# Moving start-up loads, weight sums and fill work off the critical path of a four-layer conv/attention kernel

A Trainium2 kernel in Tile, reviewed for correctness before it was run.

## The reference

~~~python
import numpy as np
import jax
import jax.numpy as jnp
def _softmax(x, axis=-1):
    return jax.nn.softmax(x, axis=axis)
def _gelu(x):
    return jax.nn.gelu(x, approximate=True)
def _silu(x):
    return jax.nn.silu(x)
def _sigmoid(x):
    return jax.nn.sigmoid(x)
def _layernorm(x, axis=-1, eps=1e-5):
    m = jnp.mean(x, axis=axis, keepdims=True)
    v = jnp.var(x, axis=axis, keepdims=True)
    return (x - m) / jnp.sqrt(v + eps)
def _scatter_add(tgt, idx, src, axis=0):
    return tgt.at[idx].add(src)
def _segment_sum(src, seg, n):
    return jax.ops.segment_sum(src, seg, n)
kernel_name = 'mk_conv_seq_d4_conv_nchw512_3b5af4'
def setup_inputs(seed: int = 0):
    np.random.seed(seed)
    _w = jnp.asarray
    def _rec_inputs():
        import jax
        import jax.numpy as jnp
        _gk = jax.random.key(seed)
        x = -0.0002928 + 1 * jax.random.normal(jax.random.fold_in(_gk, 1), (8, 512, 32, 32), jnp.float32)
        return x
    x = _rec_inputs()
    def _L0_conv_setup():
        import jax, jax.numpy as jnp
        import numpy as np
        B, C, H, W = (8, 512, 32, 32)
        MID = 64
        BN_EPS = 1e-05
        def conv1x1(x, Wt, b):
            return jnp.einsum('bchw,oc->bohw', x, Wt) + b[None, :, None, None]
        def batchnorm(x, gamma, beta):
            mu = jnp.mean(x, axis=(0, 2, 3), keepdims=True)
            var = jnp.var(x, axis=(0, 2, 3), keepdims=True)
            xn = (x - mu) * jax.lax.rsqrt(var + BN_EPS)
            return xn * gamma[None, :, None, None] + beta[None, :, None, None]
        key = jax.random.key(seed)
        ks = jax.random.split(key, 8)
        scale = 1.0 / np.sqrt(C)
        x = jax.random.normal(ks[0], (B, C, H, W), dtype=jnp.float32)
        Wf = jax.random.normal(ks[1], (MID, C), dtype=jnp.float32) * scale
        Wg = jax.random.normal(ks[2], (MID, C), dtype=jnp.float32) * scale
        Wh = jax.random.normal(ks[3], (MID, C), dtype=jnp.float32) * scale
        Wv = jax.random.normal(ks[4], (C, MID), dtype=jnp.float32) * (1.0 / np.sqrt(MID))
        return {'x': x, 'Wf': Wf, 'bf': jnp.zeros((MID,), jnp.float32), 'gamma_f': jnp.ones((MID,), jnp.float32), 'beta_f': jnp.zeros((MID,), jnp.float32), 'Wg': Wg, 'bg': jnp.zeros((MID,), jnp.float32), 'gamma_g': jnp.ones((MID,), jnp.float32), 'beta_g': jnp.zeros((MID,), jnp.float32), 'Wh': Wh, 'bh': jnp.zeros((MID,), jnp.float32), 'Wv': Wv, 'bv': jnp.zeros((C,), jnp.float32)}
    _L0_conv_all = _L0_conv_setup()
    _L0_conv_in = {k: v for k, v in _L0_conv_all.items() if k in ('Wf', 'bf', 'gamma_f', 'beta_f', 'Wg', 'bg', 'gamma_g', 'beta_g', 'Wh', 'bh', 'Wv', 'bv', )}
    del _L0_conv_all
    def _L1_conv_setup():
        import jax, jax.numpy as jnp
        import numpy as np
        EPS = 1e-05
        NUM_GROUPS = 32
        def _group_norm(x, gamma, beta):
            B, C, H, W = x.shape
            g = NUM_GROUPS
            xg = x.reshape(B, g, C // g, H * W)
            mu = jnp.mean(xg, axis=(2, 3), keepdims=True)
            var = jnp.mean(jnp.square(xg - mu), axis=(2, 3), keepdims=True)
            h = (xg - mu) * jax.lax.rsqrt(var + EPS)
            h = h.reshape(B, C, H, W)
            return h * gamma[None, :, None, None] + beta[None, :, None, None]
        key = jax.random.key(seed)
        B, C, H, W = (16, 512, 32, 32)
        ks = jax.random.split(key, 5)
        s = 1.0 / np.sqrt(C)
        return {'x': jax.random.normal(ks[0], (B, C, H, W), jnp.float32), 'gamma': jnp.ones((C,), jnp.float32), 'beta': jnp.zeros((C,), jnp.float32), 'wq': jax.random.normal(ks[1], (C, C), jnp.float32) * s, 'bq': jnp.zeros((C,), jnp.float32), 'wk': jax.random.normal(ks[2], (C, C), jnp.float32) * s, 'bk': jnp.zeros((C,), jnp.float32), 'wv': jax.random.normal(ks[3], (C, C), jnp.float32) * s, 'bv': jnp.zeros((C,), jnp.float32), 'wp': jax.random.normal(ks[4], (C, C), jnp.float32) * s, 'bp': jnp.zeros((C,), jnp.float32)}
    _L1_conv_all = _L1_conv_setup()
    _L1_conv_in = {k: v for k, v in _L1_conv_all.items() if k in ('gamma', 'beta', 'wq', 'bq', 'wk', 'bk', 'wv', 'bv', 'wp', 'bp', )}
    del _L1_conv_all
    def _L2_conv_setup():
        import jax, jax.numpy as jnp
        import numpy as np
        N, C_IN, H, W = (8, 512, 56, 56)
        CH = 128
        SCALE = CH ** (-0.5)
        BN_EPS = 1e-05
        key = jax.random.key(seed)
        ks = jax.random.split(key, 6)
        x = jax.random.normal(ks[0], (N, C_IN, H, W), dtype=jnp.float32)
        W_w = jax.random.normal(ks[1], (3 * CH, C_IN), dtype=jnp.float32) * (2.0 / C_IN) ** 0.5
        W_b = jnp.zeros((3 * CH,), dtype=jnp.float32)
        Z_w = jax.random.normal(ks[2], (C_IN, CH), dtype=jnp.float32) * (2.0 / CH) ** 0.5
        bn_gamma = jax.random.normal(ks[3], (C_IN,), dtype=jnp.float32) * 0.1
        bn_beta = jnp.zeros((C_IN,), dtype=jnp.float32)
        bn_mean = jnp.zeros((C_IN,), dtype=jnp.float32)
        bn_var = jnp.ones((C_IN,), dtype=jnp.float32)
        return {'x': x, 'W_w': W_w, 'W_b': W_b, 'Z_w': Z_w, 'bn_gamma': bn_gamma, 'bn_beta': bn_beta, 'bn_mean': bn_mean, 'bn_var': bn_var}
    _L2_conv_all = _L2_conv_setup()
    _L2_conv_in = {k: v for k, v in _L2_conv_all.items() if k in ('W_w', 'W_b', 'Z_w', 'bn_gamma', 'bn_beta', 'bn_mean', 'bn_var', )}
    del _L2_conv_all
    def _L3_conv_setup():
        import jax, jax.numpy as jnp
        import numpy as np
        BN_EPS = 1e-05
        key = jax.random.key(seed)
        ks = jax.random.split(key, 8)
        B, C, H, W_ = (64, 512, 28, 28)
        return {'x': jax.random.normal(ks[0], (B, C, H, W_), dtype=jnp.float32), 'rsign_bias': 0.1 * jax.random.normal(ks[1], (C,), dtype=jnp.float32), 'W': jax.random.normal(ks[2], (C, C), dtype=jnp.float32) * 0.05, 'bn_gamma': jnp.ones((C,), dtype=jnp.float32), 'bn_beta': jnp.zeros((C,), dtype=jnp.float32), 'bn_mean': 0.1 * jax.random.normal(ks[3], (C,), dtype=jnp.float32), 'bn_var': jax.random.uniform(ks[4], (C,), dtype=jnp.float32, minval=0.5, maxval=1.5), 'pr_slope': jax.random.uniform(ks[5], (C,), dtype=jnp.float32, minval=0.1, maxval=0.35), 'pr_shift': 0.1 * jax.random.normal(ks[6], (C,), dtype=jnp.float32), 'pr_bias': 0.1 * jax.random.normal(ks[7], (C,), dtype=jnp.float32)}
    _L3_conv_all = _L3_conv_setup()
    _L3_conv_in = {k: v for k, v in _L3_conv_all.items() if k in ('rsign_bias', 'W', 'bn_gamma', 'bn_beta', 'bn_mean', 'bn_var', 'pr_slope', 'pr_shift', 'pr_bias', )}
    del _L3_conv_all
    return {
        "x": x,
        "L0_conv_Wf": _L0_conv_in["Wf"],
        "L0_conv_bf": _L0_conv_in["bf"],
        "L0_conv_gamma_f": _L0_conv_in["gamma_f"],
        "L0_conv_beta_f": _L0_conv_in["beta_f"],
        "L0_conv_Wg": _L0_conv_in["Wg"],
        "L0_conv_bg": _L0_conv_in["bg"],
        "L0_conv_gamma_g": _L0_conv_in["gamma_g"],
        "L0_conv_beta_g": _L0_conv_in["beta_g"],
        "L0_conv_Wh": _L0_conv_in["Wh"],
        "L0_conv_bh": _L0_conv_in["bh"],
        "L0_conv_Wv": _L0_conv_in["Wv"],
        "L0_conv_bv": _L0_conv_in["bv"],
        "L1_conv_gamma": _L1_conv_in["gamma"],
        "L1_conv_beta": _L1_conv_in["beta"],
        "L1_conv_wq": _L1_conv_in["wq"],
        "L1_conv_bq": _L1_conv_in["bq"],
        "L1_conv_wk": _L1_conv_in["wk"],
        "L1_conv_bk": _L1_conv_in["bk"],
        "L1_conv_wv": _L1_conv_in["wv"],
        "L1_conv_bv": _L1_conv_in["bv"],
        "L1_conv_wp": _L1_conv_in["wp"],
        "L1_conv_bp": _L1_conv_in["bp"],
        "L2_conv_W_w": _L2_conv_in["W_w"],
        "L2_conv_W_b": _L2_conv_in["W_b"],
        "L2_conv_Z_w": _L2_conv_in["Z_w"],
        "L2_conv_bn_gamma": _L2_conv_in["bn_gamma"],
        "L2_conv_bn_beta": _L2_conv_in["bn_beta"],
        "L2_conv_bn_mean": _L2_conv_in["bn_mean"],
        "L2_conv_bn_var": _L2_conv_in["bn_var"],
        "L3_conv_rsign_bias": _L3_conv_in["rsign_bias"],
        "L3_conv_W": _L3_conv_in["W"],
        "L3_conv_bn_gamma": _L3_conv_in["bn_gamma"],
        "L3_conv_bn_beta": _L3_conv_in["bn_beta"],
        "L3_conv_bn_mean": _L3_conv_in["bn_mean"],
        "L3_conv_bn_var": _L3_conv_in["bn_var"],
        "L3_conv_pr_slope": _L3_conv_in["pr_slope"],
        "L3_conv_pr_shift": _L3_conv_in["pr_shift"],
        "L3_conv_pr_bias": _L3_conv_in["pr_bias"],
    }
def reference(x, L0_conv_Wf, L0_conv_bf, L0_conv_gamma_f, L0_conv_beta_f, L0_conv_Wg, L0_conv_bg, L0_conv_gamma_g, L0_conv_beta_g, L0_conv_Wh, L0_conv_bh, L0_conv_Wv, L0_conv_bv, L1_conv_gamma, L1_conv_beta, L1_conv_wq, L1_conv_bq, L1_conv_wk, L1_conv_bk, L1_conv_wv, L1_conv_bv, L1_conv_wp, L1_conv_bp, L2_conv_W_w, L2_conv_W_b, L2_conv_Z_w, L2_conv_bn_gamma, L2_conv_bn_beta, L2_conv_bn_mean, L2_conv_bn_var, L3_conv_rsign_bias, L3_conv_W, L3_conv_bn_gamma, L3_conv_bn_beta, L3_conv_bn_mean, L3_conv_bn_var, L3_conv_pr_slope, L3_conv_pr_shift, L3_conv_pr_bias):
    import jax
    import jax.numpy as jnp
    def _L0_conv_ref(x, Wf, bf, gamma_f, beta_f, Wg, bg, gamma_g, beta_g, Wh, bh, Wv, bv):
        import jax, jax.numpy as jnp
        import numpy as np
        B, C, H, W = (8, 512, 32, 32)
        MID = 64
        BN_EPS = 1e-05
        def conv1x1(x, Wt, b):
            return jnp.einsum('bchw,oc->bohw', x, Wt) + b[None, :, None, None]
        def batchnorm(x, gamma, beta):
            mu = jnp.mean(x, axis=(0, 2, 3), keepdims=True)
            var = jnp.var(x, axis=(0, 2, 3), keepdims=True)
            xn = (x - mu) * jax.lax.rsqrt(var + BN_EPS)
            return xn * gamma[None, :, None, None] + beta[None, :, None, None]
        b, c, h, w = x.shape
        hw = h * w
        f_x = jax.nn.relu(batchnorm(conv1x1(x, Wf, bf), gamma_f, beta_f)).reshape(b, MID, hw)
        g_x = jax.nn.relu(batchnorm(conv1x1(x, Wg, bg), gamma_g, beta_g)).reshape(b, MID, hw)
        h_x = conv1x1(x, Wh, bh).reshape(b, MID, hw)
        z = jnp.einsum('bcn,bcm->bnm', f_x, g_x)
        S = jnp.linalg.svd(z, compute_uv=False)
        sigma = S[:, 0][:, None, None]
        attn = z / sigma
        z2 = jnp.einsum('bnm,bcm->bcn', attn, h_x).reshape(b, MID, h, w)
        return conv1x1(z2, Wv, bv) + x
    def _L1_conv_ref(x, gamma, beta, wq, bq, wk, bk, wv, bv, wp, bp):
        import jax, jax.numpy as jnp
        import numpy as np
        EPS = 1e-05
        NUM_GROUPS = 32
        def _group_norm(x, gamma, beta):
            B, C, H, W = x.shape
            g = NUM_GROUPS
            xg = x.reshape(B, g, C // g, H * W)
            mu = jnp.mean(xg, axis=(2, 3), keepdims=True)
            var = jnp.mean(jnp.square(xg - mu), axis=(2, 3), keepdims=True)
            h = (xg - mu) * jax.lax.rsqrt(var + EPS)
            h = h.reshape(B, C, H, W)
            return h * gamma[None, :, None, None] + beta[None, :, None, None]
        B, C, H, W = x.shape
        N = H * W
        h = _group_norm(x, gamma, beta).reshape(B, C, N)
        q = jnp.einsum('oc,bcn->bon', wq, h) + bq[None, :, None]
        k = jnp.einsum('oc,bcn->bon', wk, h) + bk[None, :, None]
        v = jnp.einsum('oc,bcn->bon', wv, h) + bv[None, :, None]
        scale = int(C) ** (-0.5)
        logits = jnp.einsum('bcn,bcm->bnm', q, k) * scale
        attn = jax.nn.softmax(logits, axis=-1)
        o = jnp.einsum('bnm,bcm->bcn', attn, v)
        out = jnp.einsum('oc,bcn->bon', wp, o) + bp[None, :, None]
        return x + out.reshape(B, C, H, W)
    def _L2_conv_ref(x, W_w, W_b, Z_w, bn_gamma, bn_beta, bn_mean, bn_var):
        import jax, jax.numpy as jnp
        import numpy as np
        N, C_IN, H, W = (8, 512, 56, 56)
        CH = 128
        SCALE = CH ** (-0.5)
        BN_EPS = 1e-05
        n, c, h, w = x.shape
        xf = x.reshape(n, c, h * w)
        proj = jnp.einsum('oc,ncq->noq', W_w, xf) + W_b[None, :, None]
        t, p, g = jnp.split(proj, 3, axis=1)
        s = jnp.einsum('ncq,nck->nqk', t, p)
        s = jax.nn.softmax(s * SCALE, axis=2)
        att = jnp.einsum('nqv,ncv->ncq', s, g)
        z = jnp.einsum('oc,ncq->noq', Z_w, att)
        inv = bn_gamma / jnp.sqrt(bn_var + BN_EPS)
        z = z * inv[None, :, None] + (bn_beta - bn_mean * inv)[None, :, None]
        return z.reshape(n, c, h, w) + x
    def _L3_conv_ref(x, rsign_bias, W, bn_gamma, bn_beta, bn_mean, bn_var, pr_slope, pr_shift, pr_bias):
        import jax, jax.numpy as jnp
        import numpy as np
        BN_EPS = 1e-05
        c = lambda v: v[None, :, None, None]
        a = jnp.sign(x + c(rsign_bias))
        scale = jnp.mean(jnp.abs(W), axis=1)
        Wb = jnp.sign(W) * scale[:, None]
        y = jnp.einsum('bchw,oc->bohw', a, Wb)
        bn = c(bn_gamma) * (y - c(bn_mean)) * jax.lax.rsqrt(c(bn_var) + BN_EPS) + c(bn_beta)
        s = bn + x
        t = s - c(pr_shift)
        out = jnp.where(t > 0, t, c(pr_slope) * t) + c(pr_bias)
        return out
    def _gn(v, G=32, eps=1e-5):
        B_, C_, H_, W_ = v.shape
        g = v.reshape(B_, G, C_ // G, H_, W_)
        m = jnp.mean(g, axis=(2, 3, 4), keepdims=True)
        s = jnp.var(g, axis=(2, 3, 4), keepdims=True)
        return ((g - m) / jnp.sqrt(s + eps)).reshape(v.shape)
    def _ln_c(v, eps=1e-6):
        m = jnp.mean(v, axis=1, keepdims=True)
        s = jnp.var(v, axis=1, keepdims=True)
        return (v - m) / jnp.sqrt(s + eps)
    def _ln_t(v, eps=1e-5):
        m = jnp.mean(v, axis=-1, keepdims=True)
        s = jnp.var(v, axis=-1, keepdims=True)
        return (v - m) / jnp.sqrt(s + eps)
    def _to_tokens(v):
        B_, C_, H_, W_ = v.shape
        return v.reshape(B_, C_, H_ * W_).transpose(0, 2, 1)
    def _from_tokens(t, like):
        B_, C_, H_, W_ = like.shape
        return t.transpose(0, 2, 1).reshape(B_, C_, H_, W_)
    x = _L0_conv_ref(x, L0_conv_Wf, L0_conv_bf, L0_conv_gamma_f, L0_conv_beta_f, L0_conv_Wg, L0_conv_bg, L0_conv_gamma_g, L0_conv_beta_g, L0_conv_Wh, L0_conv_bh, L0_conv_Wv, L0_conv_bv)
    x = _L1_conv_ref(x, L1_conv_gamma, L1_conv_beta, L1_conv_wq, L1_conv_bq, L1_conv_wk, L1_conv_bk, L1_conv_wv, L1_conv_bv, L1_conv_wp, L1_conv_bp)
    x = _L2_conv_ref(x, L2_conv_W_w, L2_conv_W_b, L2_conv_Z_w, L2_conv_bn_gamma, L2_conv_bn_beta, L2_conv_bn_mean, L2_conv_bn_var)
    x = _L3_conv_ref(x, L3_conv_rsign_bias, L3_conv_W, L3_conv_bn_gamma, L3_conv_bn_beta, L3_conv_bn_mean, L3_conv_bn_var, L3_conv_pr_slope, L3_conv_pr_shift, L3_conv_pr_bias)
    return x
~~~

## The kernel before

This version passed the check below.

Parts that the change does not touch are left out, as marked.

~~~python
from contextlib import ExitStack
import concourse.bass as bass
import concourse.tile as tile
from concourse import mybir
from concourse._compat import with_exitstack
from concourse.masks import make_identity
F32 = mybir.dt.float32
F16 = mybir.dt.float16
I32 = mybir.dt.int32
AF = mybir.ActivationFunctionType
ALU = mybir.AluOpType
AX = mybir.AxisListType
PSUM = bass.MemoryType.PSUM
P = 128
B = 8
C = 512
N = 1024
CC = C // P
NT = N // P
HF = 512
NH = N // HF
NTH = HF // P
MID = 64
NPAIR = B // 2
EPS = 1e-5
GROUP = 16
# ... lines 27 to 54 left out
COL = {n: 4 * i for i, n in enumerate(VEC512)}
COL.update({n: 4 * len(VEC512) + i for i, n in enumerate(VEC64)})
COL["L2_conv_W_b"] = 4 * len(VEC512) + len(VEC64)
NCOL = COL["L2_conv_W_b"] + 2
NSTEP = 11
GUARD = 1e20
RATIO = 8.0
PACK = 1026.0
ROUND = 1.5 * 2.0**23
EBUFS = 8
@with_exitstack
def kernel_body(
    ctx: ExitStack,
    tc: tile.TileContext,
    x: bass.AP,
    w_fg: bass.AP,
    w_h: bass.AP,
    w_v0: bass.AP,
    w_q: bass.AP,
    w_k: bass.AP,
# ... lines 75 to 79 left out
    cols: bass.AP,
    rows: bass.AP,
    out: bass.AP,
):
    nc = tc.nc
    mm = nc.tensor.matmul
    const = ctx.enter_context(tc.tile_pool(name="const", bufs=1))
    wpool = ctx.enter_context(tc.tile_pool(name="weights", bufs=1))
    keep = ctx.enter_context(tc.tile_pool(name="keep", bufs=1))
    xpool = ctx.enter_context(tc.tile_pool(name="x", bufs=2))
    stat = ctx.enter_context(tc.tile_pool(name="stat", bufs=2))
    spin = ctx.enter_context(tc.tile_pool(name="spin", bufs=2))
    fpool = ctx.enter_context(tc.tile_pool(name="f", bufs=2))
    dram = ctx.enter_context(tc.tile_pool(name="dram", bufs=1, space=bass.MemoryType.DRAM))
    psum = {}
    def wide():
        return psum["wide"].tile([P, N], F32, tag="wide", name="wide")
    def quad():
        return psum["bank"].tile([P, 4, P], F32, tag="bank", name="quad")
    def bank():
        return psum["bank"].tile([P, HF], F32, tag="bank", name="bank")
    def psum_pools(stack, wides, banks):
        psum.clear()
        for name, n in (("wide", wides), ("bank", banks)):
            if n:
                psum[name] = stack.enter_context(
                    tc.tile_pool(name=f"{name}{n}", bufs=n, space=PSUM, reuse_waits="tile")
                )
    def load_x(b, split=False):
        t = xpool.tile([P, CC, N], F32, tag="x", name="xt")
        src = x[b].rearrange("(cc p) n -> p cc n", p=P)
        for cc in range(CC):
            for ns in [half(h) for h in range(NH)] if split and not cc else [slice(0, N)]:
                nc.sync.dma_start(out=t[:, cc, ns], in_=src[:, cc, ns])
        return t
    def half(i):
        return bass.ts(i, HF)
    def side(i):
        return slice(i * MID, (i + 1) * MID)
    sbw = {}
    def load_w(name, src, shape, pool=wpool, eng=nc.sync, tag=None):
        t = pool.tile(shape, F32, tag=tag or name, name=name)
        eng.dma_start(out=t, in_=src)
        sbw[name] = t
        return t
    early = ctx.enter_context(ExitStack())
    psum_pools(early, 2, 4)
    a1 = early.enter_context(tc.tile_pool(name="a1", bufs=1))
    fg = sbw["fg"] = a1.tile([P, CC, P], F32, tag="fg", name="fg")
    for cc in range(CC):
        nc.scalar.dma_start(out=fg[:, cc, :], in_=w_fg[:, cc, :])
    first = load_x(0, True)
    load_w("h", w_h, [P, CC, MID], a1, nc.scalar)
    ident = const.tile([P, P], F32, tag="ident", name="ident")
    make_identity(nc, ident)
    def block_ones(size, value, name):
        n = P // size
        member = const.tile([P, n], F32, tag=name + "_m", name=name + "_m")
# ... lines 138 to 140 left out
        t = const.tile([P, n, size], F32, tag=name, name=name)
# ... lines 142 to 144 left out
        return t.rearrange("p g j -> p (g j)")
    mask2 = block_ones(MID, 1.0, "mask2")
    gmat = block_ones(GROUP, 1.0 / GROUP, "gmat")
    fold = a1.tile([P, 2, MID], F32, tag="fold", name="fold")
    for i in range(2):
        nc.vector.tensor_tensor(fold[:, i, :], ident[:, 0:MID], ident[:, MID:P], ALU.add)
    nc.vector.tensor_scalar(fold, fold, 0.5, None, ALU.mult)
    fold = fold.rearrange("p g j -> p (g j)")
    ct = const.tile([P, NCOL], F32, tag="ct", name="ct")
    nc.scalar.dma_start(out=ct, in_=cols)
    bg_row = const.tile([P, P], F32, tag="bg_row", name="bg_row")
    nc.gpsimd.dma_start(out=bg_row, in_=rows[MID + C :].partition_broadcast(P))
    bvc = const.tile([P, CC], F32, tag="bvc", name="bvc")
    nc.gpsimd.dma_start(out=bvc, in_=rows[MID : MID + C].rearrange("(cc p) -> p cc", p=P))
    bhc = const.tile([P, 1], F32, tag="bhc", name="bhc")
    wv2 = const.tile([P, C], F32, tag="wv2", name="wv2")
    for i in range(2):
        both = side(i)
        nc.gpsimd.dma_start(out=bhc[both, :], in_=rows[0:MID].rearrange("(p o) -> p o", o=1))
        nc.gpsimd.dma_start(out=wv2[both, :], in_=w_v0)
    minus_half = const.tile([P, CC], F32, tag="minus_half", name="minus_half")
    nc.gpsimd.memset(minus_half, -0.5)
    quarters = const.tile([P, NSTEP], F32, tag="quarters", name="quarters")
    for s in range(NSTEP):
        nc.gpsimd.memset(quarters[:, s : s + 1], 0.25**s)
    def vec(name):
        return ct[:, COL[name] : COL[name] + CC]
    def col(name, i):
        return ct[:, COL[name] + i : COL[name] + i + 1]
    def rsqrt_eps(pool, var, n, name):
        v = pool.tile([P, n], F32, tag=name + "_v", name=name + "_v")
        r = pool.tile([P, n], F32, tag=name + "_r", name=name + "_r")
        e = pool.tile([P, n], F32, tag=name + "_e", name=name + "_e")
        nc.vector.tensor_scalar(v, var, EPS, None, ALU.add)
        nc.gpsimd.tensor_tensor(r, v, minus_half[:, 0:n], ALU.pow)
        nc.vector.tensor_tensor(e, r, r, ALU.mult)
        nc.vector.tensor_tensor(e, e, v, ALU.mult)
# ... lines 182 to 184 left out
    f_dram = [dram.tile([P, HF], F32, name=f"f_dram{b}") for b in range(B)]
    gm = [keep.tile([P, 3, P], F32, tag=f"gm{j}", name=f"gm{j}") for j in range(NPAIR)]
    sw3 = wpool.tile([P, CC, C // 2], F16, tag="sw3", name="sw3")
    round3 = const.tile([P, 1], F32, tag="round3", name="round3")
    nc.gpsimd.memset(round3, ROUND)
    ps3 = const.tile([P, CC], F32, tag="ps3", name="ps3")
    pb3 = const.tile([P, CC], F32, tag="pb3", name="pb3")
    rb3 = const.tile([P, CC], F32, tag="rb3", name="rb3")
    sa3 = const.tile([P, CC], F32, tag="sa3", name="sa3")
    cb3 = const.tile([P, CC], F32, tag="cb3", name="cb3")
    inv2 = const.tile([P, CC], F32, tag="inv2", name="inv2")
    bb2 = const.tile([P, CC], F32, tag="bb2", name="bb2")
    wu = wpool.tile([P, CC, C], F32, tag="wu", name="wu")
    wo = wpool.tile([P, CC, C], F32, tag="wo", name="wo")
    bu = const.tile([P, CC], F32, tag="bu", name="bu")
    bo = const.tile([P, CC], F32, tag="bo", name="bo")
    bvo = const.tile([P, CC], F32, tag="bvo", name="bvo")
    su = wpool.tile([P, 3, 2, C // 2], F32, tag="su", name="su")
    so = wpool.tile([P, 3, 2, C // 2], F32, tag="so", name="so")
    order = [B - 2, B - 1] + list(range(B - 2))
    resident, pvs = {}, {}
    def evacuate(k, dst, ps, bias):
        if k % 2:
            nc.scalar.activation(dst, ps, AF.Identity, bias=bias)
        else:
            nc.vector.tensor_scalar(dst, ps, bias, None, ALU.add)
    def load_f(b):
        t = fpool.tile([P, HF], F32, tag="f", name="fb")
        nc.sync.dma_start(out=t, in_=f_dram[b])
        return t
    def weights0(b):
        rr = side(b % 2)
        ps = bank()
        mm(out=ps, lhsT=gm[b // 2][rr, 0, :], rhs=wv2[rr, :], start=True, stop=True)
        t = fpool.tile([P, C], F32, tag="pv", name="pv", bufs=2)
        if b % 2:
            nc.vector.tensor_copy(t, ps)
        else:
            nc.scalar.copy(t, ps)
        return t
    def quarters_of(t, rows, cols):
        return [t[:, rows[k], cols[m]] for m in range(2) for k in range(2)]
    def sums_of(a, more):
        a11, a12, a21, a22 = a
        s1, s2, s4 = more
        tt = nc.vector.tensor_tensor
        tt(s1, a21, a22, ALU.add)
        tt(s2, s1, a11, ALU.subtract)
        tt(a21, a11, a21, ALU.subtract)
        tt(s4, a12, s2, ALU.subtract)
        return {"A11": a11, "A12": a12, "A22": a22, "S1": s1, "S2": s2, "S3": a21, "S4": s4}
    def differences_of(b, more):
        b11, b12, b21, b22 = b
        t1, t2, t4, t3 = (list(more) + [b12])[:4]
        tt = nc.vector.tensor_tensor
        tt(t1, b12, b11, ALU.subtract)
# ... lines 241 to 244 left out
    def seven(term, c11, c12, c21, c22, b1=None, b2=None, exp=None, then=None):
        def move(dst, ps, bias):
            if bias is None:
                nc.scalar.copy(dst, ps)
            else:
                nc.scalar.activation(dst, ps, AF.Identity, bias=bias)
        def plus(ps, bias, u, dst):
            if bias is None:
                nc.vector.tensor_tensor(dst, ps, u, ALU.add)
            else:
                nc.vector.scalar_tensor_tensor(dst, ps, bias, u, ALU.add, ALU.add)
        pa, va = term(None, "A11", "B11", True, False)
        nc.scalar.copy(c21, va)
        yield
        _, vb = term(None, "S2", "T2", True, True)
        plus(vb, None, c21, c21)
        yield
        pd, vd = term(None, "S3", "T3", True, False)
        plus(vd, None, c21, c22)
        yield
        pc, vc = term(None, "S1", "T1", True, False)
        move(c12, vc, b2)
        nc.gpsimd.tensor_tensor(c22, c22, c12, ALU.add)
        yield
        term(pa, "A12", "B21", False, True)
        if exp is None:
            move(c11, va, b1)
        else:
            nc.scalar.activation(c11, va, AF.Exp, scale=exp)
        yield
        term(pc, "S4", "B22", False, True)
        plus(vc, b1, c21, c12)
        yield
        term(pd, "A22", "T4", False, True)
        plus(vd, b2, c21, c21)
        if then is not None:
            then()
        yield
    def product_of(lt, rhs, view=None, parts=1):
        def term(ps, ka, kb, first, last):
            fresh = ps is None
            if fresh:
                ps = bank()
            w = HF // parts
            for q in range(parts):
                for k in range(2):
                    mm(
                        out=ps[:, q * w : (q + 1) * w],
                        lhsT=lt(ka, kb, q, k),
                        rhs=rhs(ka, kb, q, k),
                        start=first and q == 0 and k == 0,
                        stop=last and k == 1,
                        skip_group_check=True,
                    )
            return ps, ps if view is None else view(ps)
        return term
    weights = {}
    def enter(xt, f, pv):
        st = stat.tile([P, CC, NH, 6], F32, tag="st1", name="st1")
        mv = stat.tile([P, CC, 2], F32, tag="mv1", name="mv1")
        for oc in range(CC):
            banks = [bank() for h in range(NH)]
            for h, ps in enumerate(banks):
                mm(
                    out=ps,
                    lhsT=pv[side(h), bass.ts(oc, P)],
                    rhs=f[side(h), :],
                    start=True,
                    stop=True,
# ... lines 314 to 323 left out
        mean = stat.tile([P, CC], F32, tag="mean1", name="mean1")
        dev = stat.tile([P, CC], F32, tag="dev1", name="dev1")
# ... lines 326 to 334 left out
        sc = rsqrt_eps(stat, ps[:, 0:CC], CC, "r1")
        bi = stat.tile([P, CC], F32, tag="bi1", name="bi1")
        nc.vector.tensor_tensor(sc, sc, vec("L1_conv_gamma"), ALU.mult)
        nc.vector.tensor_tensor(mean, mean, bo, ALU.add)
        nc.vector.tensor_tensor(bi, mean, sc, ALU.mult)
        nc.vector.tensor_tensor(bi, vec("L1_conv_beta"), bi, ALU.subtract)
        norm[:] = sc, bi
        yield
    norm = []
    def normal(env, xt, by_halves=False):
        sc, bi = norm
        ht = env["big"].tile([P, CC, N], F32, tag="h", name="h")
        for ns in [half(h) for h in range(NH)] if by_halves else [slice(0, N)]:
            for cc in range(CC):
                s1, b1 = sc[:, cc : cc + 1], bi[:, cc : cc + 1]
                hs, xs = ht[:, cc, ns], xt[:, cc, ns]
                if cc % 2:
                    nc.scalar.activation(hs, xs, AF.Identity, bias=b1, scale=s1)
                else:
                    nc.vector.tensor_scalar(hs, xs, s1, b1, ALU.mult, ALU.add)
        return ht
    chunks = [slice(0, 2), slice(2, 4)]
    def split_h(env, ht):
        hs = env["big"].tile([P, 3, 2, HF], F32, tag="hs", name="hs")
        b = [ht[:, chunks[k], half(n)] for k in range(2) for n in range(2)]
        return differences_of(b, [hs[:, i] for i in range(3)])
    def make_u(env, hb, got):
        ut = env["big"].tile([P, CC, N], F32, tag="uv", name="ut")
        wa = weights["u"]
        def done():
            us = env["big"].tile([P, 3, 2, HF], F32, tag="us", name="us")
            got.append(
                sums_of(quarters_of(ut, chunks, [half(0), half(1)]), [us[:, i] for i in range(3)])
            )
        for i in range(2):
# ... lines 370 to 373 left out
            yield from seven(
# ... lines 375 to 380 left out
                bu[:, 2 + i : 3 + i],
                then=done if i else None,
            )
    def make_v(hb, vt):
        wa = weights["o"]
        w = C // 2
        for i in range(0, NTH, 2):
# ... lines 388 to 392 left out
            )
            lo, hi = slice(i, i + 2), slice(NTH + i, NTH + i + 2)
            yield from seven(
                term, vt[:, lo, 0:w], vt[:, hi, 0:w], vt[:, lo, w:], vt[:, hi, w:]
            )
    def scores1(env, hb, ua, es):
        scale = float(C) ** -0.5
        esum = env["small"].tile([P, N], F32, tag="esum", name="esum", bufs=1)
        for i in range(NTH):
            lo, hi = (env["e"].tile([P, N], F32, tag="e", name="e") for _ in range(2))
# ... lines 403 to 412 left out
            if i == 0:
                nc.vector.tensor_tensor(esum, lo, hi, ALU.add)
            else:
                nc.vector.tensor_tensor(esum, esum, lo, ALU.add)
                nc.vector.tensor_tensor(esum, esum, hi, ALU.add)
        es.append(esum)
    def values1(env, xt, vt, es, r, more):
        tt = nc.vector.tensor_tensor
        small = env["small"]
        w = C // 2
        a11, a12, a21, a22 = quarters_of(
            vt, [slice(0, NTH), slice(NTH, NT)], [slice(0, w), slice(w, C)]
        )
        s2 = more[:, 0, :].rearrange("p (t c) -> p t c", c=w)
        t2 = more[:, 1:3, :].rearrange("p i (t n) -> p (i t) n", n=HF)
        e11, e12, e21, e22 = (
            [es[k * NTH + t][:, half(n)] for t in range(NTH)] for k in range(2) for n in range(2)
        )
        def group(ps, a, e, r_, first, last):
            for t in range(NTH):
                mm(
                    out=ps,
                    lhsT=a[:, t, bass.ts(r_, P)],
                    rhs=e[t],
                    start=first and t == 0,
                    stop=last and t == NTH - 1,
                    skip_group_check=True,
                )
# ... lines 441 to 444 left out
        def temp(k):
            return small.tile([P, HF], F32, tag=("half_a", "half_b")[k], name="o_" + "ab"[k])
# ... lines 447 to 499 left out
    def project2(env, xt, made):
        big = env["big"]
        tpg = big.tile([P, 3, N], F32, tag="us", name="tpg")
# ... lines 503 to 505 left out
        xb = differences_of(
            [xt[:, chunks[k], half(n)] for k in range(2) for n in range(2)],
            [env["e"].tile([P, 2, HF], F32, tag="e", name="xd") for i in range(4)],
# ... lines 509 to 541 left out
    def leave(env, xt, dst, halves=range(NH), signs=None):
        small = env["small"]
        for h in halves:
            sg = env["e"].tile([P, CC, HF], F16, tag="e", name="sg")
# ... lines 546 to 549 left out
            for j in range(CC // 2):
                both = env["e"].tile([P, 2, HF], F32, tag="e", name="both")
# ... lines 552 to 571 left out
                for y, ps, oc in ((y1, sums[0], j), (y2, sums[1], j + 2)):
# ... lines 573 to 575 left out
                    up = small.tile([P, HF], F32, tag="half_a", name="up3")
# ... lines 577 to 589 left out
    def unpacked(env):
        t = env["big"].tile([P, 2 * CC, N], F16, tag="h", name="signs")
        lo, hi = (t[:, i].rearrange("p (cc c) -> p cc c", c=C // 2) for i in range(2))
        near = env["big"].tile([P, 6, HF], F32, tag="hs", name="near")
# ... lines 594 to 598 left out
    def count_bad(env):
        g = 2 * B * 4
        fine = env["small"].tile([g, NH, P], F32, tag="half_a", name="fine")
        other = env["small"].tile([g, NH, P], F32, tag="half_b", name="other")
        nbad = late.tile([g, 1], F32, tag="nbad", name="nbad")
        nc.vector.tensor_scalar(fine, guard, 1.0 / GUARD, None, ALU.is_gt)
        nc.vector.tensor_scalar(other, guard, GUARD, None, ALU.is_lt)
        nc.vector.tensor_tensor(fine, fine, other, ALU.mult)
        for h in range(NH):
            one = slice(0, g // 2)
            nc.vector.scalar_tensor_tensor(
                other[one, h, :], guard[one, 1 - h, :], RATIO, guard[one, h, :], ALU.mult, ALU.is_gt
# ... lines 611 to 622 left out
    def scores2(env, pt, tt, fill):
        es, esum = [], None
        for t in range(NT):
            e = env["e"].tile([P, N], F32, tag="e", name="e")
            for h in range(NH):
                ps = bank()
                mm(
# ... lines 630 to 636 left out
            if t == 1:
                esum = env["small"].tile([P, N], F32, tag="esum", name="esum", bufs=1)
# ... lines 639 to 644 left out
    def inverse_sums(env, esum, row):
        ps = bank()
        for h in range(NH):
            mm(
                out=ps[side(h), :],
                lhsT=ones2[:, 0:MID],
                rhs=esum[:, half(h)],
                start=True,
                stop=True,
            )
        r = env["small"].tile([P, HF], F32, tag="rsum", name="rsum", bufs=1)
        nc.vector.reciprocal(r, ps)
        full = env["small"].tile([P, NH, HF], F32, tag="rfull", name="rfull", bufs=1)
        for h in range(NH):
            for i in range(2):
                nc.sync.dma_start(out=full[side(i), h, :], in_=r[side(h), :])
        for h in range(NH):
            nc.sync.dma_start(
                out=guard[4 * row : 4 * row + 4, h, :],
                in_=r[h * MID : h * MID + 1, :].rearrange("o (a b) -> o a b", b=P),
            )
        return full
    def entering(n):
        b = order[n]
        f = load_f(b)
        def steps():
            while b // 2 not in ready:
                next(behind)
            if b % 2 == 0:
# ... lines 674 to 679 left out
    def fast(env, n, hb, ua):
        b = order[n]
        xt = resident.pop(b)
        more = n + 1 < B
        ahead = iter(())
        count = [0]
        def chore(every):
            count[0] += 1
            if count[0] % every == 0:
                next(behind, None)
        es = [None] * NT
        for k, _ in enumerate(scores1(env, hb, ua, es)):
            if rest3 and k % 2:
                if next(rest3[0], "end") == "end":
                    rest3.pop()
                    if more and order[n + 1] not in resident:
                        resident[order[n + 1]] = load_x(order[n + 1])
            if k == 8 and more:
                ahead = entering(n + 1)
            if k >= 11 and k % 3 == 0:
                next(ahead, None)
            chore(2)
        for _ in ahead:
            pass
        esum = es.pop()
        vt = env["big"].tile([P, NT, C], F32, tag="uv", name="vt")
        for k, _ in enumerate(make_v(hb, vt)):
# ... lines 707 to 709 left out
        scratch = env["big"].tile([P, 3, N], F32, tag="us", name="scratch")
        got = []
        steps = iter(())
        for k, _ in enumerate(values1(env, xt, vt, es, r, scratch)):
            chore(2)
            if k == 5 and more:
                nxt = resident[order[n + 1]]
                hb = split_h(env, normal(env, nxt))
        signs = None
        if more:
            steps = make_u(env, hb, got)
        else:
            signs = unpacked(env)
        def fill(k=1):
# ... lines 724 to 731 left out
        def values2(h, ts):
# ... lines 733 to 742 left out
            if t == NT - 1:
                att = env["small"].tile([P, HF], F32, tag="half_b", name="att")
# ... lines 745 to 754 left out
        att = values2(1, range(NTH, NT))
        count = iter(()) if more else count_bad(env)
        next(count, None)
        fill()
# ... lines 759 to 764 left out
        rest3.append(leave(env, xt, dst, [1], signs))
        if not more:
            for _ in rest3.pop():
                next(count, None)
        return hb, got[0] if more else None
    def chain(j, split):
        ff, gg, gh = (gm[j][:, i, :] for i in range(3))
        tr = spin.tile([P, NSTEP + 1], F32, tag="tr", name="tr")
        def column(name):
            return spin.tile([P, 1], F32, tag=name, name=name)
        def products(a, at):
            ps = [bank()] if not split else [bank(), bank()]
            pa, pb = ps[0][:, 0:P], ps[-1][:, 0:P] if split else ps[0][:, P : 2 * P]
            mm(out=pa, lhsT=at, rhs=a, start=True, stop=True)
            mm(out=pb, lhsT=a, rhs=at, start=True, stop=True)
            return ps[0], pa, pb
        def evict(got, r=None, again=None, full=None):
            both, pa, pb = got
            cur = spin.tile([P, 2, P], F32, tag="cur", name="cur")
            parts = [(cur[:, 0], pa), (cur[:, 1], pb)]
            if not split:
                parts = [(cur.rearrange("p i c -> p (i c)"), both[:, 0 : 2 * P])]
            for i, (dst, ps) in enumerate(parts):
                if r is None:
                    if i or not split:
                        nc.scalar.copy(dst, ps)
                    else:
# ... lines 792 to 799 left out
        def diagonal(u, v):
            d = spin.tile([P, P], F32, tag="diag", name="diag", bufs=1)
# ... lines 802 to 840 left out
        ln = spin.tile([P, NSTEP], F32, tag="ln", name="ln")
# ... lines 842 to 865 left out
    a2 = early.enter_context(tc.tile_pool(name="a2", bufs=2))
    fs, gs = ([a1.tile([P, HF], F32, tag=f"{n}{b}", name=f"{n}{b}") for b in range(B)] for n in "fg")
    ht_pair = [a1.tile([P, NT, P], F32, tag=f"ht{j}", name=f"ht{j}") for j in range(NPAIR)]
    st = a1.tile([P, 2, B, 6], F32, tag="st", name="st")
    def turn(b, src, dst, k):
        tp = quad()
        for i in range(4):
            nc.tensor.transpose(tp[:, i, :], src[:, bass.ts(i, P)], ident)
        to = dst.rearrange("p (h t) c -> p h t c", t=4)[:, :, :, side(b % 2)]
        tp = tp.rearrange("p t (h c) -> p h t c", c=MID)
        if k:
            nc.scalar.copy(to, tp)
        else:
            nc.vector.tensor_copy(to, tp)
    def sign_weights():
        w3 = sbw["w3"]
        sign = a1.tile([P, CC, C], F16, tag="sign", name="sign")
        absw = a1.tile([P, 2, C], F32, tag="absw", name="absw")
# ... lines 884 to 891 left out
    def scale_signs(total):
        ones = a1.tile([P, 1], F32, tag="ones", name="ones")
# ... lines 894 to 919 left out
    def scale_z():
        rep = a1.tile([P, CC, P], F32, tag="absw", name="rep")
        nc.vector.tensor_copy(rep, inv2.unsqueeze(2).to_broadcast([P, CC, P]))
        ps = bank()
        for oc in range(CC):
            mm(out=ps[:, bass.ts(oc, P)], lhsT=rep[:, oc, :], rhs=ident, start=True, stop=True)
        nc.vector.tensor_tensor(sbw["z"], sbw["z"], ps, ALU.mult)
    nat = {}
    def natural(name, tag):
        t = nat[name] = a1.tile([P, CC, C], F32, tag=tag, name="nat_" + name)
        for i in range(CC // 2):
            tp = wide().rearrange("p (o c j) -> p o c j", o=2, j=P)
            for k in range(2):
                for cc in range(CC):
                    nc.tensor.transpose(
                        tp[:, k, cc, :], sbw[name][:, cc, bass.ts(2 * i + k, P)], ident
                    )
            dst = t[:, 2 * i : 2 * i + 2, :].rearrange("p o (c j) -> p o c j", j=P)
            nc.scalar.copy(dst[:, 0], tp[:, 0])
            nc.vector.tensor_copy(dst[:, 1], tp[:, 1])
            yield
    later = {
# ... lines 942 to 944 left out
        4: [("v", w_v, a1)],
        6: [("z", w_z, wpool), ("tpg", w_tpg, wpool)],
    }
    shapes = {"z": [P, C], "tpg": [P, CC, 3 * P]}
    w0 = [sbw["fg"][:, :, 0:MID], sbw["fg"][:, :, MID:], sbw["h"]]
    last = None
    for b in range(B):
        xt = load_x(b) if b else first
        for name, src, pool in later.get(b, ()):
            load_w(name, src, shapes.get(name, [P, CC, C]), pool)
        if b >= B - 2:
            resident[b] = xt
        banks = [bank() for _ in w0]
        def products(i, cc):
            for h in range(NH):
                mm(
                    out=banks[i][side(h), :],
                    lhsT=w0[i][:, cc, :],
                    rhs=xt[:, cc, half(h)],
                    start=cc == 0,
                    stop=cc == CC - 1,
                )
        if b == 0:
            for cc in range(CC):
                for i in range(3):
                    products(i, cc)
        for i in range(3):
            if b == B - 1 and i == 2:
                for _ in natural("q", "w3"):
                    pass
            if b:
                for cc in range(CC):
                    products(i, cc)
            if i == 0:
                nc.scalar.copy(fs[b], banks[i])
                nc.vector.bn_stats(st[:, 0, b, :], fs[b])
            elif i == 1:
                nc.vector.tensor_copy(gs[b], banks[i])
                nc.vector.bn_stats(st[:, 1, b, :], gs[b])
                if last is not None:
                    turn(last[0], last[1], ht_pair[last[0] // 2], 0)
        hraw = a2.tile([P, HF], F32, tag="hraw", name="hraw")
        nc.scalar.activation(hraw, banks[2], AF.Identity, bias=bhc)
        last = b, hraw
        if b == 3:
# ... lines 990 to 992 left out
    def product(lt, rhs, dst, vector):
        for i in range(CC // 2):
            ps = wide()
            for k in range(2):
                for oc in range(CC):
# ... lines 998 to 1003 left out
                    )
                    if k == 0 or oc < CC - 1:
                        yield
            to = dst[:, 2 * i : 2 * i + 2, :].rearrange("p o c -> p (o c)")
            if i % 2 and vector:
                nc.vector.tensor_copy(to, ps)
            else:
                nc.scalar.copy(to, ps)
            yield
    def biases():
        for w, rhs, dst in (
            (nat["k"], [col("L1_conv_bq", k) for k in range(CC)], bu),
            (sbw["p"], [bvc[:, k : k + 1] for k in range(CC)], bo),
        ):
            for i in range(CC):
# ... lines 1019 to 1027 left out
                if dst is bu:
                    nc.vector.tensor_copy(bu[:, i : i + 1], ps[:, 0:1])
                else:
                    nc.vector.tensor_tensor(
                        bo[:, i : i + 1], ps[:, 0:1], col("L1_conv_bp", i), ALU.add
# ... lines 1033 to 1049 left out
    def turned_pair(j):
        ft = a2.tile([P, NT, P], F32, tag="ft", name="ft")
        gt = a2.tile([P, NT, P], F32, tag="gt", name="gt")
# ... lines 1053 to 1061 left out
    def relu(b, i):
        t = (fs, gs)[i][b]
        nc.scalar.activation(t, t, AF.Relu, bias=bi0[:, i : i + 1], scale=sc0[:, i : i + 1])
        if i == 0:
            nc.sync.dma_start(out=f_dram[b], in_=t)
    mv = a1.tile([P, 2, 2], F32, tag="mv", name="mv")
    mean = a1.tile([P, 2], F32, tag="mean", name="mean")
    dev = a1.tile([P, 2], F32, tag="dev", name="dev")
# ... lines 1070 to 1083 left out
    bi0 = a1.tile([P, 2], F32, tag="bi0", name="bi0")
    m0 = a1.tile([P, 2], F32, tag="m0", name="m0")
# ... lines 1086 to 1097 left out
    def sums_u():
        a11, a12, a21, a22 = quarters_of(wu, chunks, cols2)
        s1, s2, s4 = (su[:, i] for i in range(3))
        weights["u"] = {
            "A11": a11, "A12": a12, "A22": a22, "S1": s1, "S2": s2, "S3": a21, "S4": s4
        }
        for args in (
            (s1, a21, a22, ALU.add),
            (s2, s1, a11, ALU.subtract),
            (a21, a11, a21, ALU.subtract),
            (s4, a12, s2, ALU.subtract),
        ):
            nc.vector.tensor_tensor(*args)
            yield
    cols2 = [slice(0, C // 2), slice(C // 2, C)]
    def filler():
        yield from natural("v", "k")
# ... lines 1115 to 1121 left out
        for j in rest:
            for _ in grams(j):
                next(sums, None)
                yield
                if next(between, "end") != "end":
                    yield
        yield from product(nat["v"], sbw["p"], wo, False)
    todo = filler()
    for _ in range(5):
# ... lines 1131 to 1137 left out
    with tc.manual_schedule(engines={mybir.EngineType.PE}):
        steps = entering(0)
        for k, _ in enumerate(chain(jl, True)):
            for _ in range(2 - k % 2 if k <= 2 * NSTEP else 4):
                next(todo, None)
            for args in (next(relus, None),):
                if args:
                    relu(*args)
        for k in range(CC + 2):
            next(steps)
            for _ in range(2 if k < CC else 6):
                next(todo, None)
        for _ in todo:
            pass
    early.close()
    late = ctx.enter_context(tc.tile_pool(name="late", bufs=1))
    ones2 = late.tile([P, P], F32, tag="ones2", name="ones2")
    nc.vector.memset(ones2, 1.0)
    guard = late.tile([2 * B * 4, NH, P], F32, tag="guard", name="guard")
    bad = late.tile([1, 1], I32, tag="bad", name="bad")
    with ExitStack() as main:
        psum_pools(main, 0, 8)
        big = main.enter_context(tc.tile_pool(name="big", bufs=1, reuse_waits="tile"))
        epool = main.enter_context(tc.tile_pool(name="epool", bufs=EBUFS))
        small = main.enter_context(tc.tile_pool(name="small", bufs=3))
        env.update({"big": big, "e": epool, "small": small})
        got = []
        hb = split_h(env, normal(env, resident[order[0]], True))
        for _ in make_u(env, hb, got):
            pass
        ua = got[0]
        weights["o"] = sums_of(quarters_of(wo, chunks, cols2), [so[:, i] for i in range(3)])
        sp = late.tile([P, 3, 2, P], F32, tag="sp", name="sp")
        tp = quarters_of(sbw["tpg"], chunks, [slice(0, P), slice(P, 2 * P)])
        weights["tp"] = sums_of(tp, [sp[:, i] for i in range(3)])
        for n in range(B):
            hb, ua = fast(env, n, hb, ua)
    def attention(env, scores, scale, apply):
        at = None
        for t in range(NT):
            ps = wide()
            scores(ps, t)
            small = env["small"]
            top = small.tile([P, 1], F32, tag="top", name="top")
            tot = small.tile([P, 1], F32, tag="tot", name="tot")
            e = env["e"].tile([P, N], F32, tag="e", name="e")
# ... lines 1184 to 1188 left out
            if t % NTH == 0:
                at = env["big"].tile([P, NT, HF], F32, tag="at", name="at")
            for q in range(NT // 4):
                tp = bank().rearrange("p (i c) -> p i c", c=P)
                for i in range(4):
                    nc.tensor.transpose(tp[:, i, :], e[:, bass.ts(4 * q + i, P)], ident)
                dst = at[:, bass.ts(q, 4), bass.ts(t % NTH, P)]
                if q % 2:
                    nc.scalar.copy(dst, tp)
                else:
                    nc.vector.tensor_copy(dst, tp)
            if t % NTH == NTH - 1:
                apply(t // NTH, at)
    def general(env, xt, b, dst):
        for _ in enter(xt, load_f(b), weights0(b)):
            pass
        ht = normal(env, xt)
        ut = env["big"].tile([P, CC, N], F32, tag="u", name="u")
        vt = env["big"].tile([P, NT, C], F32, tag="v", name="v")
        for oc in range(CC):
            for h in range(NH):
                ps = bank()
                for cc in range(CC):
# ... lines 1212 to 1219 left out
        for t in range(NT):
            ps = bank()
            for cc in range(CC):
                mm(
                    out=ps,
                    lhsT=ht[:, cc, bass.ts(t, P)],
                    rhs=wo[:, cc, :],
                    start=cc == 0,
                    stop=cc == CC - 1,
                )
            nc.vector.tensor_copy(vt[:, t, :], ps)
        def rows1(ps, t):
            for h in range(NH):
                for cc in range(CC):
                    mm(
# ... lines 1235 to 1258 left out
        def rows2(ps, t):
            for h in range(NH):
                mm(
                    out=ps[:, half(h)],
# ... lines 1263 to 1267 left out
        def apply2(h, at):
# ... lines 1269 to 1271 left out
            att = env["small"].tile([P, HF], F32, tag="half_a", name="att")
# ... lines 1273 to 1277 left out
    with tc.If(verdict[0] > 0):
        with (
            ExitStack() as stack,
            tc.tile_pool(name="gbig", bufs=1) as big,
            tc.tile_pool(name="gepool", bufs=4) as epool,
            tc.tile_pool(name="gsmall", bufs=2) as small,
# ... lines 1284 to 1291 left out
def kernel(**inputs):
# ... lines 1293 to 1318 left out
    args = [
        nc.dram_tensor(f"in_{n}", v.shape, mybir.dt.from_np(v.dtype), kind="ExternalInput").ap()
        for n, v in given.items()
    ]
    args.append(nc.dram_tensor("out_0", (B, C, N), F32, kind="ExternalOutput").ap())
# ... lines 1324 to 1328 left out
~~~

## The change

The change shortens the start of the kernel and the hand-over from the first phase to the main loop. Small row constants move from the GPSIMD queue to the sync queue at batch 4, and the third projection of batch 0 runs after the first two. The Strassen operand sums of `wo` and `tpg` move from before the main loop into the first batch's score loop, pinned to their place in the Vector queue. The first normalisation runs wholly on VectorE, the `late` pool waits per tile, and more filler steps go between the early steps of `enter`.

~~~diff
--- before.py
+++ after.py
@@ -152,17 +152,18 @@
     fold = fold.rearrange("p g j -> p (g j)")
     ct = const.tile([P, NCOL], F32, tag="ct", name="ct")
     nc.scalar.dma_start(out=ct, in_=cols)
     bg_row = const.tile([P, P], F32, tag="bg_row", name="bg_row")
-    nc.gpsimd.dma_start(out=bg_row, in_=rows[MID + C :].partition_broadcast(P))
     bvc = const.tile([P, CC], F32, tag="bvc", name="bvc")
-    nc.gpsimd.dma_start(out=bvc, in_=rows[MID : MID + C].rearrange("(cc p) -> p cc", p=P))
     bhc = const.tile([P, 1], F32, tag="bhc", name="bhc")
     wv2 = const.tile([P, C], F32, tag="wv2", name="wv2")
     for i in range(2):
-        both = side(i)
-        nc.gpsimd.dma_start(out=bhc[both, :], in_=rows[0:MID].rearrange("(p o) -> p o", o=1))
-        nc.gpsimd.dma_start(out=wv2[both, :], in_=w_v0)
+        nc.gpsimd.dma_start(out=bhc[side(i), :], in_=rows[0:MID].rearrange("(p o) -> p o", o=1))
+    def load_rows():
+        nc.sync.dma_start(out=bg_row, in_=rows[MID + C :].partition_broadcast(P))
+        nc.sync.dma_start(out=bvc, in_=rows[MID : MID + C].rearrange("(cc p) -> p cc", p=P))
+        for i in range(2):
+            nc.sync.dma_start(out=wv2[side(i), :], in_=w_v0)
     minus_half = const.tile([P, CC], F32, tag="minus_half", name="minus_half")
     nc.gpsimd.memset(minus_half, -0.5)
     quarters = const.tile([P, NSTEP], F32, tag="quarters", name="quarters")
     for s in range(NSTEP):
@@ -223,13 +224,15 @@
             nc.scalar.copy(t, ps)
         return t
     def quarters_of(t, rows, cols):
         return [t[:, rows[k], cols[m]] for m in range(2) for k in range(2)]
-    def sums_of(a, more):
+    def sums_of(a, more, queued=False):
         a11, a12, a21, a22 = a
         s1, s2, s4 = more
         tt = nc.vector.tensor_tensor
-        tt(s1, a21, a22, ALU.add)
+        first = tt(s1, a21, a22, ALU.add)
+        if queued:
+            tc.keep_in_program_order(first)
         tt(s2, s1, a11, ALU.subtract)
         tt(a21, a11, a21, ALU.subtract)
         tt(s4, a12, s2, ALU.subtract)
         return {"A11": a11, "A12": a12, "A22": a22, "S1": s1, "S2": s2, "S3": a21, "S4": s4}
@@ -340,16 +343,16 @@
         nc.vector.tensor_tensor(bi, vec("L1_conv_beta"), bi, ALU.subtract)
         norm[:] = sc, bi
         yield
     norm = []
-    def normal(env, xt, by_halves=False):
+    def normal(env, xt, alone=False):
         sc, bi = norm
         ht = env["big"].tile([P, CC, N], F32, tag="h", name="h")
-        for ns in [half(h) for h in range(NH)] if by_halves else [slice(0, N)]:
+        for ns in [half(h) for h in range(NH)] if alone else [slice(0, N)]:
             for cc in range(CC):
                 s1, b1 = sc[:, cc : cc + 1], bi[:, cc : cc + 1]
                 hs, xs = ht[:, cc, ns], xt[:, cc, ns]
-                if cc % 2:
+                if cc % 2 and not alone:
                     nc.scalar.activation(hs, xs, AF.Identity, bias=b1, scale=s1)
                 else:
                     nc.vector.tensor_scalar(hs, xs, s1, b1, ALU.mult, ALU.add)
         return ht
@@ -693,8 +696,13 @@
                 if next(rest3[0], "end") == "end":
                     rest3.pop()
                     if more and order[n + 1] not in resident:
                         resident[order[n + 1]] = load_x(order[n + 1])
+            if n == 0 and k == 2:
+                weights["o"] = sums_of(quarters_of(wo, chunks, cols2), [so[:, i] for i in range(3)], True)
+            if n == 0 and k == 6:
+                tp = quarters_of(sbw["tpg"], chunks, [slice(0, P), slice(P, 2 * P)])
+                weights["tp"] = sums_of(tp, [sp[:, i] for i in range(3)], True)
             if k == 8 and more:
                 ahead = entering(n + 1)
             if k >= 11 and k % 3 == 0:
                 next(ahead, None)
@@ -951,8 +959,10 @@
     for b in range(B):
         xt = load_x(b) if b else first
         for name, src, pool in later.get(b, ()):
             load_w(name, src, shapes.get(name, [P, CC, C]), pool)
+        if b == 4:
+            load_rows()
         if b >= B - 2:
             resident[b] = xt
         banks = [bank() for _ in w0]
         def products(i, cc):
@@ -965,15 +975,15 @@
                     stop=cc == CC - 1,
                 )
         if b == 0:
             for cc in range(CC):
-                for i in range(3):
+                for i in range(2):
                     products(i, cc)
         for i in range(3):
             if b == B - 1 and i == 2:
                 for _ in natural("q", "w3"):
                     pass
-            if b:
+            if b or i == 2:
                 for cc in range(CC):
                     products(i, cc)
             if i == 0:
                 nc.scalar.copy(fs[b], banks[i])
@@ -1144,18 +1154,19 @@
                 if args:
                     relu(*args)
         for k in range(CC + 2):
             next(steps)
-            for _ in range(2 if k < CC else 6):
+            for _ in range(3 if k < CC else 5):
                 next(todo, None)
         for _ in todo:
             pass
     early.close()
-    late = ctx.enter_context(tc.tile_pool(name="late", bufs=1))
+    late = ctx.enter_context(tc.tile_pool(name="late", bufs=1, reuse_waits="tile"))
     ones2 = late.tile([P, P], F32, tag="ones2", name="ones2")
     nc.vector.memset(ones2, 1.0)
     guard = late.tile([2 * B * 4, NH, P], F32, tag="guard", name="guard")
     bad = late.tile([1, 1], I32, tag="bad", name="bad")
+    sp = late.tile([P, 3, 2, P], F32, tag="sp", name="sp")
     with ExitStack() as main:
         psum_pools(main, 0, 8)
         big = main.enter_context(tc.tile_pool(name="big", bufs=1, reuse_waits="tile"))
         epool = main.enter_context(tc.tile_pool(name="epool", bufs=EBUFS))
@@ -1165,12 +1176,8 @@
         hb = split_h(env, normal(env, resident[order[0]], True))
         for _ in make_u(env, hb, got):
             pass
         ua = got[0]
-        weights["o"] = sums_of(quarters_of(wo, chunks, cols2), [so[:, i] for i in range(3)])
-        sp = late.tile([P, 3, 2, P], F32, tag="sp", name="sp")
-        tp = quarters_of(sbw["tpg"], chunks, [slice(0, P), slice(P, 2 * P)])
-        weights["tp"] = sums_of(tp, [sp[:, i] for i in range(3)])
         for n in range(B):
             hb, ua = fast(env, n, hb, ua)
     def attention(env, scores, scale, apply):
         at = None
~~~

## The check

The check is the build for the chip, then a run in the instruction-level simulator with its race detector on. The run must end, and the outputs must be finite and agree with the reference within bounds. The ways it can end:

A. it passes
B. a data race: two accesses to the same memory (SBUF, PSUM or DRAM) that nothing orders, a PSUM bank conflict among them
C. a semaphore race: a wait that different increments can meet, or an increment or clear that is not ordered with a wait and can change what the wait sees
D. deadlock or hang: instructions wait on each other for ever, whether the build finds the cycle, the simulator stops, or the run times out
E. NaN or inf turns up in an output or on the way
F. wrong values: finite, but they differ from the reference by more than the check allows
G. a read of memory that was never written or still holds another tile's data, or an access out of bounds
H. the build refuses the kernel: no space, an operand or instruction that the hardware rules do not allow, or a check of the builder such as low-precision accumulation
I. the chip stops the program with an error

## The review, before the run

**Moved weight sums.** This change reorders the most work.
- `weights["o"]` is now set at `n == 0 and k == 2` of the loop over `scores1`. Its reader shown is `make_v`, a generator started after that loop in the same call.
- `weights["tp"]` is set at `k == 6`. Its consumer, `project2`, belongs to the second attention, after `values1`.
- The loop does reach those counts. `scores1` has four trips, and `seven` yields seven times per call, so about 28 yields. The old code already relied on `k == 8` and `k >= 11`.
- The in-place write `tt(a21, a11, a21, ALU.subtract)` alters `wo` and `tpg`. Between the old and new positions only score products and `behind` chain steps are traced, and in the visible lines these use `hb`, `ua` and `gm`.
- All four operations run on VectorE, and Tile tracks their read and write dependences. Only the first is pinned. The second needs `s1`, the third has a write-after-read on `a21`, and the fourth needs `s2`.
- `sp`, `so` and `cols2` are closure variables bound before `fast` is called. `tp` becomes a local of `fast`.

**`tc.keep_in_program_order(first)`.** This deserves the least trust, because nothing shown proves its signature or its effect. If it holds the instruction at its traced place in the Vector queue, no cycle follows. Everything it waits for is traced earlier, and slots of tag `bank` are granted in traced order, so later matmuls cannot take the banks that earlier evacuations need.

**`late` with `reuse_waits="tile"`.**
- The same option is already used for `big` and the PSUM pools over the same freed space.
- `ones2` has one VectorE memset, and `sp` is written only by VectorE.
- The visible writes of `guard` all go out on the sync queue, so the first write's wait covers the later ones. Sixteen rows of four fill its 64 partitions.
- `sp` only moves its `tile()` call, so the pool size is unchanged.

**Row loads.**
- `load_rows` runs at `b == 4`. `wv2` is read by `weights0` in `entering`, and `bvc` by `biases` in the filler, both after the batch loop.
- `bg_row` holds the last row segment, most plausibly used after the batch statistics.
- `bhc` is needed by `hraw` in batch 0 and stays up front on GPSIMD.
- The transfers have no cast or accumulate, so the sync queue is permitted. The access patterns are unchanged.
- `load_x(4)` ahead of them waits for batch 2's slot, whose readers are all traced earlier, so that wait closes no cycle.

**Batch 0 products.** The early loop covers `i` 0 and 1. `if b or i == 2` then covers `i` 2 for batch 0 and all three for later batches, so each bank gets each `cc` exactly once. `start=cc == 0` writes 64-partition halves, which lie in different quadrants; by the Trainium skill's page on PSUM, clearing in one does not touch the other. First-write order of the three banks is still 0, 1, 2, within four slots.

**Filler pacing under the manual PE order.**
- Filler steps done before `next(steps)` at k = 0..5 were 0, 2, 4, 6, 8, 14. They are now 0, 3, 6, 9, 12, 17.
- `enter` reads `bo`, which the filler writes. The filler is never behind its old position, so `bo` cannot become a read before its write.
- The filler reads nothing visible that `enter` produces.
- `enter` takes at most two banks per step out of four. The visible `product` holds a `wide` across its yields, not a bank.

**`normal(..., alone=True)`.** All four chunks of both halves are written by `tensor_scalar` with the same scale and bias. Coverage is complete, the arithmetic matches, and the only caller passes the flag by position.

**Numerics.** The sums are the same expressions on the same data. The one changed operation is Identity activation against fp32 multiply-add.

Chances: A 0.78, B 0.04, C 0.01, D 0.05, E 0.01, F 0.02, G 0.03, H 0.05, I 0.01.

Forecast: A

## The result

The version passed the check. It also gave the right result on a Trainium2 chip.

## Which parts matter

Each of these was run through the same check:

- the change without its part at lines 1153 to 1172 (from `late = ctx.enter_context(tc.tile_pool(name="late", bufs=1))`) of the kernel before: gave wrong values ("output 0 (8, 512, 32, 32): relative error 3.013e-01 (under 2e-2 is asked for); farthest at (7, 188, 22, 24): 4.596501350402832 for 1.8668265342712402")

## Why

The version passed the check and was also right on a Trainium2 chip. One part was tested by leaving it out; the rest below is read from the code.

**Moved sums.** `sums_of` overwrites one of its inputs:

`tt(a21, a11, a21, ALU.subtract)`

It therefore must run exactly once on `wo` and once on `tpg`. The change adds the calls in `fast`, guarded by `n == 0 and k == 2` and `n == 0 and k == 6`. It deletes the old calls before `for n in range(B):`. Old lines 1153 to 1172 contain both the `late` line and those old calls, so the run without that part makes each call twice.

Worked out, the first call gives S1 = a21 + a22, S2 = a21 + a22 − a11, S3 = a11 − a21 and S4 = a12 − S2. The second call starts with a21 already replaced by a11 − a21:
- S1 becomes a11 − a21 + a22.
- S2 becomes a22 − a21.
- The third operand turns back into the original a21.
- S4 becomes a12 − a22 + a21.

All four derived operands are wrong but finite. This fits the reported "relative error 3.013e-01 (under 2e-2 is asked for)". The doubling precedes the first `make_v` in `fast`, so no batch would be spared.

That run also dropped `reuse_waits="tile"` from `late` and moved `sp` back. It does not test those two alone, but the doubled sums suffice to give wrong values.

**The sums come before their readers.** `make_v(hb, vt)` is iterated after the `scores1` loop of the same call, so `weights["o"]` is set first. `scores1` has four trips. If each makes one call of `seven`, which yields seven times, k runs from 0 to 27, and k = 2 and k = 6 both fall in the first trip. A guard above the last k would have left the key unset at the first reader.

All eight operations run on VectorE on tracked tiles. The Trainium skill's page "VectorE: DVE Perf Modes" says that program order alone does not make a same-engine read-after-write safe, so the tracked dependences carry `s1` to `s2` and `s2` to `s4`.

**Row loads.** `load_rows()` runs at `b == 4`. The visible readers, `weights0` for `wv2` and `biases` for `bvc`, are used after the batch loop. `bhc`, read by `hraw` from batch 0, stays in front. Had `bhc` moved along, batch 0 would have read it before any write.

**Batch 0 products.** The first loop covers `range(2)`, and `if b or i == 2` adds the third. Each bank gets each `cc` once, with `start=cc == 0`. Keeping `range(3)` beside the new condition would have run the third product twice; its second `start` would merely have begun the sum afresh.

**Filler pacing.** Extra filler steps before the six `next(steps)` calls go from 0, 2, 4, 6, 8, 14 to 0, 3, 6, 9, 12, 17. The filler is never behind its old place, so `bo` is not written later relative to `enter`.

**Not settled.** What `tc.keep_in_program_order` does is not shown, and no run leaves it out. Whether `reuse_waits="tile"` on `late`, the row loads or the pacing matter singly is not run. Whether the check enters the fallback under `tc.If(verdict[0] > 0)` is not shown.

## On a chip

The result states that this version was also right on a Trainium2 chip, so the simulator pass has that confirmation. The result does not say how many chip runs were made or whether the start became faster; nothing shown settles either.

## The review in hindsight

The forecast was right. The deciding step was following the moved sums from writer to reader: `make_v` starts only after the `scores1` loop, and the guards at k = 2 and k = 6 are reached. Its other checks, of the batch 0 products, the `bhc` exception and the filler counts, agree with the pass.

The review noticed the key property, that the in-place write "alters `wo` and `tpg`", and used it only to look for readers between the old and new positions. It did not draw the second consequence: `sums_of` cannot be applied twice, so deleting the old calls is as necessary as adding the new ones. The run without that part shows wrong values. The code shows this in `tt(a21, a11, a21, ALU.subtract)`, since a second pass turns a11 − a21 back into a21. The gap did not affect the forecast, because the change does delete the old calls.

Calling `tc.keep_in_program_order` the least trusted place was fair, as nothing shown defines it. The pass shows only that it did no harm here.

## What to carry to other kernels

When a preparation step is moved, check first whether it overwrites its own inputs; if so, count its executions over all trips and paths, since a second one can silently give finite wrong numbers. Then check that the new guard is reached before the first reader. When a run with a part left out fails, look at everything the part contained, including deletions, before crediting the most striking line in it.
